# A change to a kernel

A Trainium2 kernel in raw Bass for eight cores. Each change is traced through the code before it is run; then its result is given, and at the end why.

## The inputs

From the reference program:

~~~python
kernel_name = 'mk_prb_d1_jaxref_2048_1bb340'
def setup_inputs(seed: int = 0):
    np.random.seed(seed)
    _w = jnp.asarray
    def _L0_attn_setup():
        import jax, jax.numpy as jnp
        import numpy as np
        D_MODEL = 2048
        B, L = (4, 2048)
        def _dwconv(x, w, b):
            y = jax.lax.conv_general_dilated(x, w, window_strides=(1,), padding=[(2, 0)], feature_group_count=x.shape[1], dimension_numbers=('NCH', 'OIH', 'NCH'))
            return y + b[None, :, None]
        key = jax.random.key(seed)
        ks = jax.random.split(key, 12)
        D = D_MODEL
        s = 0.02
        inp = {'u': jax.random.normal(ks[0], (B, L, D), jnp.float32), 'Wq': jax.random.normal(ks[1], (D, D), jnp.float32) * s, 'bq': jnp.zeros((D,), jnp.float32), 'Wk': jax.random.normal(ks[2], (D, D), jnp.float32) * s, 'bk': jnp.zeros((D,), jnp.float32), 'Wv': jax.random.normal(ks[3], (D, D), jnp.float32) * s, 'bv': jnp.zeros((D,), jnp.float32), 'convq_w': jax.random.normal(ks[4], (D, 1, 3), jnp.float32) * 0.5, 'convq_b': jnp.zeros((D,), jnp.float32), 'convk_w': jax.random.normal(ks[5], (D, 1, 3), jnp.float32) * 0.5, 'convk_b': jnp.zeros((D,), jnp.float32), 'ssm_kernel': jax.random.normal(ks[6], (D, L), jnp.float32) * 0.01, 'D_skip': jax.random.normal(ks[7], (D,), jnp.float32), 'Wo': jax.random.normal(ks[8], (D, D), jnp.float32) * s, 'bo': jnp.zeros((D,), jnp.float32)}
        return inp
    _L0_attn_in = _L0_attn_setup()
    def _L0_ffn_setup():
        import jax, jax.numpy as jnp
        import numpy as np
        D_MODEL = 2048
        D_FF = 8192
        BATCH = 4
        SEQ = 2048
        MAX_EXP = 4
        NUM_BITS = 8
        C_CHUNKS = 2
        SCALE = 0.1
        def _pow2_ternary(key, out_dim, in_dim, max_exp):
            k1, k2 = jax.random.split(key)
            t = jax.random.randint(k1, (out_dim, in_dim), -1, 2).astype(jnp.float32)
            e = jax.random.randint(k2, (out_dim, in_dim), 0, max_exp + 1).astype(jnp.float32)
            return t * jnp.exp2(-e)
        def _lookup_act(h):
            total_bits = NUM_BITS * C_CHUNKS
            qmax = 2 ** (total_bits - 1) - 1
            qmin = -2 ** (total_bits - 1)
            q = jnp.clip(jnp.round(h / SCALE), qmin, qmax)
            return jax.nn.gelu(q * SCALE)
        key = jax.random.key(seed)
        kx, k1, k2 = jax.random.split(key, 3)
        x = jax.random.normal(kx, (BATCH, SEQ, D_MODEL), dtype=jnp.float32)
        W1 = _pow2_ternary(k1, D_FF, D_MODEL, MAX_EXP)
        W2 = _pow2_ternary(k2, D_MODEL, D_FF, MAX_EXP)
        return {'x': x, 'W1': W1, 'W2': W2}
    _L0_ffn_in = _L0_ffn_setup()
    _d = {
        "L0_attn_u": _L0_attn_in["u"],
        "L0_attn_Wq": _L0_attn_in["Wq"],
        "L0_attn_bq": _L0_attn_in["bq"],
        "L0_attn_Wk": _L0_attn_in["Wk"],
        "L0_attn_bk": _L0_attn_in["bk"],
        "L0_attn_Wv": _L0_attn_in["Wv"],
        "L0_attn_bv": _L0_attn_in["bv"],
        "L0_attn_convq_w": _L0_attn_in["convq_w"],
        "L0_attn_convq_b": _L0_attn_in["convq_b"],
        "L0_attn_convk_w": _L0_attn_in["convk_w"],
        "L0_attn_convk_b": _L0_attn_in["convk_b"],
        "L0_attn_ssm_kernel": _L0_attn_in["ssm_kernel"],
        "L0_attn_D_skip": _L0_attn_in["D_skip"],
        "L0_attn_Wo": _L0_attn_in["Wo"],
        "L0_attn_bo": _L0_attn_in["bo"],
        "L0_ffn_W1": _L0_ffn_in["W1"],
        "L0_ffn_W2": _L0_ffn_in["W2"],
    }
    _x0 = _d["L0_attn_u"]
    _d["L0_attn_u"] = jax.random.normal(jax.random.fold_in(jax.random.key(seed), 1), (2, 4096, 2048), dtype=_x0.dtype)
    del _x0
    return _d
~~~

## The kernel

This version passes the check below. Parts that the changes do not touch are left out, as marked.

~~~python
import numpy as np
from contextlib import ExitStack
import concourse.bass as bass
import concourse.mybir as mybir
from concourse.bass_utils import run_bass_kernel_spmd
F32 = mybir.dt.float32
BF16 = mybir.dt.bfloat16
I16 = mybir.dt.int16
AF = mybir.ActivationFunctionType
OP = mybir.AluOpType
NCORES = 8
B, L, D, DFF, KLEN = 2, 4096, 2048, 8192, 2048
CPB = NCORES // B
NOWN = L // CPB
NT = 25
HIST = KLEN + 1
EC = D // 128
FC = DFF // 128
BL = 512
NB = (NOWN + KLEN) // BL
NW = NB - 1
GR = 4
GS = D // GR
MAGIC = 12582912.0
ROWS_B = 32
SEGS = [(0, 342, 0), (342, 684, 0), (684, 1025, 0), (1025, 1537, 1),
        (1537, 2049, 1), (2049, 2561, 2), (2561, 3073, 2)]
V_BQ, V_BK, V_BV, V_CQ, V_CK, V_CQB, V_CKB, V_VALID, V_ZMASK = (
    0, 16, 32, 48, 96, 144, 160, 176, 180)
NVEC = 184
HU = 1024
def make_tables():
    n = np.arange(256, dtype=np.float64)[:, None] + 0.5
    k = np.arange(256, dtype=np.float64)[None, :]
    dc = np.cos(np.pi * (2 * k + 1) / 512 * n)
    ds = -np.sin(np.pi * (2 * k + 1) / 512 * n)
    nh, kh = n[:128], k[:, :128]
    soc = np.cos(np.pi * (2 * kh + 1) / 256 * nh)
    sos = -np.sin(np.pi * (2 * kh + 1) / 256 * nh)
    sec = np.cos(np.pi * kh / 128 * nh)
# ... lines 41 to 43 left out
    for t in (dc, ds):
        for kt in range(2):
            for o in range(2):
                tiles.append(t[kt * 128:(kt + 1) * 128, o * 128:(o + 1) * 128])
    tiles += [soc, sos, sec, ses]
    for t in (dc, ds):
        for o in range(2):
            tiles.append(t[255:127:-1, o * 128:(o + 1) * 128])
    fwd = np.concatenate(tiles, axis=1).astype(np.float32)
    p = 512 + np.arange(512, dtype=np.float64)[None, :]
    kk = np.arange(128, dtype=np.float64)[:, None]
    inv = []
    for th in (2 * np.pi * (2 * kk + 1) / 1024, 2 * np.pi * (2 * (kk + 128) + 1) / 1024,
               2 * np.pi * (4 * kk + 2) / 1024, 2 * np.pi * kk / 256):
        inv.append(2.0 / 1024 * np.cos(th * (p + 1)))
        inv.append(-2.0 / 1024 * np.sin(th * (p + 1)))
    inv[6][0, :] = 1.0 / 1024
    inv[7][0, :] = (1.0 / 1024) * (-1.0) ** p[0]
    return fwd, np.concatenate(inv, axis=1).astype(np.float32)
T_DC, T_DS, T_SOC, T_SOS, T_SEC, T_SES, T_DCR, T_DSR = 0, 4, 8, 9, 10, 11, 12, 14
def row_layout(w):
    r = w.shape[0] // 128
    return np.ascontiguousarray(
        w.reshape(r, 128, 2, 8, 128).transpose(0, 2, 4, 3, 1).reshape(r, 2, 128, HU))
# ... lines 68 to 80 left out
    def cols(v):
        return v.reshape(16, 128).T
    cq, ck = f["L0_attn_convq_w"][:, 0, :], f["L0_attn_convk_w"][:, 0, :]
    vecs = np.concatenate(
        [cols(f["L0_attn_bq"]), cols(f["L0_attn_bk"]), cols(f["L0_attn_bv"])]
        + [cols(cq[:, j]) for j in range(3)] + [cols(ck[:, j]) for j in range(3)]
        + [cols(f["L0_attn_convq_b"]), cols(f["L0_attn_convk_b"])], axis=1)
# ... lines 88 to 106 left out
        src = max(t0 - HIST, 0)
# ... lines 108 to 121 left out
def build_nc():
    nc = bass.Bass("TRN2", target_bir_lowering=False)
    def din(name, shape):
        return nc.dram_tensor(name, list(shape), F32, kind="ExternalInput").ap()
    x_slab = din("x_slab", (NT * 128, D))
# ... lines 127 to 136 left out
    out = nc.dram_tensor("out", [NOWN, D], F32, kind="ExternalOutput").ap()
    kvw_sp = nc.dram_tensor("kvw_sp", [D, 2 * NW * BL], BF16, kind="Internal").ap()
    khat_sp = nc.dram_tensor("khat_sp", [GR, 9, 128, 4, GS], BF16, kind="Internal").ap()
    kvt_sp = nc.dram_tensor("kvt_sp", [5, 128, 10 * GS], BF16, kind="Internal").ap()
    a_sp = nc.dram_tensor("a_sp", [ROWS_B, 128, NOWN], BF16, kind="Internal").ap()
    with ExitStack() as S:
        def sem(name):
            return S.enter_context(nc.semaphore(name))
        def alloc(stack, name, cols, dt=BF16, **kw):
            return stack.enter_context(nc.sbuf_tensor("sb_" + name, [128, cols], dt, **kw))
        psum = S.enter_context(nc.psum_tensor("ps", [128, 4096], F32))
        def bank(i):
            return psum[:, 512 * i:512 * (i + 1)]
        vecs = alloc(S, "vecs", NVEC, F32)
# ... lines 151 to 157 left out
        SK = ExitStack()
# ... lines 159 to 162 left out
        KR = 5
        kst = [kvw[2][:, (4 + i) * GS:(5 + i) * GS] for i in range(KR)]
        dskb = kvw[2][0:1, 9 * GS:10 * GS]
        SA = ExitStack()
        high = alloc(SA, "high", 8 * 2050)
        hist3 = [t.rearrange("p (h t) -> p h t", h=8) for t in (low, high)]
        ring_a = ring + [ub[i].bitcast(BF16) for i in range(2)] + [
            alloc(SA, f"ringa{i}", HU) for i in range(2)]
        kp = [alloc(SA, f"kp{i}", 3076) for i in range(2)]
        vv = [alloc(SA, f"vv{i}", 3072) for i in range(2)]
        ident = alloc(SA, "ident", 128)
        bkg = alloc(SA, "bkg", 48, F32)
        bvg = alloc(SA, "bvg", 48, F32)
        st6 = [alloc(SA, f"st6{i}", 24, F32) for i in range(2)]
        NM = 4
        mvs = [alloc(SA, f"mvs{i}", 4, F32) for i in range(NM)]
        SL = ExitStack()
        xt = [alloc(SL, f"xt{i}", D, F32)[:, :] for i in range(3)]
        xt += [kvw[i].bitcast(F32)[:, 0:D] for i in range(2)]
        NX = len(xt)
        xnb = [alloc(SL, f"xnb{i}", D) for i in range(2)]
# ... lines 184 to 190 left out
        SB = ExitStack()
# ... lines 192 to 204 left out
        def prod_part(g, m, c):
            if c == 0 and g % 2 == 1:
                return pr1[:, 2 * m * GS:2 * (m + 1) * GS]
            return pr[:, (8 * m + 2 * c) * GS:(8 * m + 2 * c + 2) * GS]
# ... lines 209 to 222 left out
        for ec in range(16):
            units += [(d_wk[ec, 0], 4 * ec % 8), (d_wk[ec, 1], (4 * ec + 1) % 8),
                      (d_wv[ec, 0], (4 * ec + 2) % 8), (d_wv[ec, 1], (4 * ec + 3) % 8)]
        UB = len(units)
# ... lines 227 to 231 left out
        UD = len(units)
# ... lines 233 to 235 left out
        nload, before, seen = [], [], {}
        for i, (_, slot) in enumerate(units):
            phys = slot if slot < 4 else (slot if i < UB else slot + 4)
            nload.append(seen.get(phys, (0, None))[0] + 1)
            before.append(seen.get(phys, (0, None))[1])
            seen[phys] = (nload[i], i)
        def unit_tile(i):
            slot = units[i][1]
            return ring_a[slot] if i < UB else ring_d[slot]
        s_w = [sem(f"s_w{i}") for i in range(12)]
        def unit_sem(i):
            slot = units[i][1]
            return s_w[slot if slot < 4 else (slot if i < UB else slot + 4)]
        s_wu, s_wd = sem("s_wu"), sem("s_wd")
        s_vec, s_tab, s_idt, s_invt = sem("s_vec"), sem("s_tab"), sem("s_idt"), sem("s_invt")
        s_x = [sem(f"s_x{i}") for i in range(NX)]
        s_ln, s_rcp, s_rstd, s_nrm = sem("s_ln"), sem("s_rcp"), sem("s_rstd"), sem("s_nrm")
        s_tp, s_eva, s_evd = sem("s_tp"), sem("s_eva"), sem("s_evd")
        s_bias = sem("s_bias")
        s_kvmm, s_kvev = sem("s_kvmm"), sem("s_kvev")
        s_pad, s_dv, s_conv, s_kv, s_win = (
            sem("s_pad"), sem("s_dv"), sem("s_conv"), sem("s_kv"), sem("s_win"))
        s_kvst = sem("s_kvst")
        s_raw = sem("s_raw")
# ... lines 260 to 264 left out
        s_xmm, s_xev, s_kh, s_kh3 = sem("s_xmm"), sem("s_xev"), [sem("s_kh0"), sem("s_kh1")], sem("s_kh3")
        s_ta, s_tb, s_tc, s_td, s_p = sem("s_ta"), sem("s_tb"), sem("s_tc"), sem("s_td"), sem("s_p")
        s_imm, s_y2 = sem("s_imm"), sem("s_y2")
        s_qmm, s_qev, s_qa, s_q = sem("s_qmm"), sem("s_qev"), sem("s_qa"), sem("s_q")
        s_bq = sem("s_bq")
        s_fmm, s_fq, s_fz, s_gelu = sem("s_fmm"), sem("s_fq"), sem("s_fz"), sem("s_gelu")
        s_ast = [sem("s_ast0"), sem("s_ast1")]
        s_ald = sem("s_ald")
        s_bo = sem("s_bo")
        s_xr = [sem(f"s_xr{i}") for i in range(8)]
        s_dmm, s_xb, s_ob = sem("s_dmm"), sem("s_xb"), sem("s_ob")
        s_ost = [sem(f"s_ost{i}") for i in range(8)]
        tiles_of_seg = [3, 6, 8, 12, 16, 20, 24]
        pend = [(ec, kv, sg) for sg in range(7) for ec in range(2) for kv in range(2)]
        after_tile = []
        for k in range(NT):
            got = []
            while pend and len(got) < 2 and tiles_of_seg[pend[0][2]] <= k - 1:
                got.append(pend.pop(0))
            after_tile.append(got)
        after_tile[-1] += pend
        start_jobs = [j for got in after_tile for j in got]
        main_jobs = [(ec, kv, sg) for ec in range(2, 16) for kv in range(2) for sg in range(7)]
        akv = start_jobs + main_jobs
        aidx = {j: n for n, j in enumerate(akv)}
        kv_need = [1 + max(n for j, n in aidx.items() if j[0] == ec) for ec in range(16)]
        kjobs = [(g, j) for g in range(GR) for j in range(4)]
        NK = 8 * len(kjobs)
        kev_of = (1, 2, 3, 4, 5, 6, 8, 10)
        kev_entry = (1, 2, 3, 4, 5, 6, 7, 9, 10)
        entry_row = (0, 1, 2, 3, 4, 5, 6, 8, 7)
        ab_count = [n + sum(j == 0 for _, j in kjobs[:n]) for n in range(17)]
        def kst_free(E, e):
            if e >= KR:
                E.wait_ge(s_kst[e % KR], 16 * (e // KR))
        def seg_cols(sg, kv):
            s, e, _ = SEGS[sg]
            return (max(s, 1) if kv else s), e
        def unit_free(i):
            if i % 2 == 0:
                return s_wu, i // 2 + 1
            if i < UB:
                return s_kvmm, aidx[(i // 4, i // 2 % 2, 6)] + 1
            if i < UD:
                kind, r = jobs[(i - UB) // 2]
                return (s_qmm, 3 * r + 3) if kind == "Q" else (s_fmm, ftile[(r, 1)] + 1)
            p, q = (i - UD) // 40, (i - UD) % 40 // 2
            return (s_dmm, 8 * p + 8) if q == 19 else (s_wd, 19 * p + q + 1)
        def put_tokens(copy, half, k):
            src = bank(4 + 2 * (k % 2) + half).bitcast(BF16).rearrange("p (h t) -> p h t", h=8)
            h0, h1 = 8 * half, 8 * half + 8
            if k == 0:
                return copy(hist3[half][:, :, 0:1], src[:, :, 127:128])
            if k <= 16:
                last = copy(hist3[half][:, :, 128 * k - 127:128 * k + 1], src)
                if k == 16:
                    last = copy(own3[:, h0:h1, 0:2], src[:, :, 126:128])
                return last
            o = 2 + 128 * (k - 17)
            return copy(own3[:, h0:h1, o:o + 128], src)
        def seg_tokens(sg, kv, h):
            s, e = seg_cols(sg, kv)
            if s >= HIST:
                return own3[:, h, s - 2047:e - 2047]
            return hist3[h // 8][:, h % 8, s:e]
        arrive = [(n, (n - 3) % 3, "ahead") for n in range(3, 8)]
        arrive += [(n, n, "transpose") for n in range(3)]
# ... lines 332 to 340 left out
        frows = [r for kind, r in jobs if kind == "F"]
        ftile = {(r, tj): 2 * n + tj for n, r in enumerate(frows) for tj in range(2)}
        jt = [(kind, r, x) for kind, r in jobs for x in range(3 if kind == "Q" else 2)]
        jt_of = {t: n for n, t in enumerate(jt)}
        QSPAN = [(0, 342), (342, 684), (684, 1026)]
        def row_bank(t):
            return bank(jt_of[t] % 3)
        def inv_step(s):
            if s >= 4 and s % 4 < 2:
                return s // 4 - 1, s % 4
            return None
        def step_tiles(s):
            tiles = [("F", 2 * s, 0), ("F", 2 * s, 1), ("F", 2 * s + 1, 0), ("F", 2 * s + 1, 1)]
            nx = [3, 3, 2, 3] if s == 0 else [0, 0, 0, 3]
            if s + 1 < 16:
                tiles += [("Q", s + 1, x) for x in range(3)]
                nx += [2, 2, 3]
            return list(zip(tiles, nx if s + 2 < 16 else [0] * 7))
        blk = S.enter_context(nc.Block())
        @blk.gpsimd
        def _(E):
            E.dma_start(out=ident[:, :], in_=d_ident[:, :]).then_inc(s_idt, 16)
            def unit(i):
                if before[i] is not None:
                    E.wait_ge(*unit_free(before[i]))
                if i == UD + 4:
                    E.wait_ge(s_fmm, 2 * FC)
                E.dma_start(out=unit_tile(i)[:, :], in_=units[i][0]).then_inc(unit_sem(i), 16)
            def ssm_load(n):
                g, j = kjobs[n]
                if n >= 1:
                    E.wait_ge(s_fold, n)
                E.dma_start(out=raw, in_=d_ssm[g, j]).then_inc(s_raw, 16)
                if j == 0:
                    E.dma_start(out=dskb, in_=d_dskip[g]).then_inc(s_dsk, 16)
            for i in range(8):
                unit(i)
            E.wait_ge(s_nrm, 16)
            E.dma_start(out=fwdk[:, :], in_=d_fwd[:, :]).then_inc(s_tab, 16)
            ssm_load(0)
            nk = 1
            for pair in range(4, 32):
                if nk < 16 and 7 * (pair - 7) > 8 * (nk - 2) + 3:
                    ssm_load(nk)
                    nk += 1
                unit(2 * pair)
                unit(2 * pair + 1)
            for i in range(UB, len(units)):
                if i == UB + 12:
                    E.wait_ge(s_win, 16)
                    E.dma_start(out=invt[:, :], in_=d_inv[:, :]).then_inc(s_invt, 16)
                unit(i)
        @blk.sync
        def _(E):
            def x_tile(k):
                if k >= NX:
                    E.wait_ge(s_nrm, k - NX + 1)
                E.dma_start(out=xt[k % NX], in_=x_slab[k * 128:(k + 1) * 128, :]
                            ).then_inc(s_x[k % NX], 16)
            x_tile(0)
            E.dma_start(out=vecs[:, :], in_=d_vecs[:, :]).then_inc(s_vec, 16)
            for k in range(1, NT):
                x_tile(k)
            def kv_store(ec):
                E.wait_ge(s_win, ec + 1)
                E.dma_start(out=kvw_sp[ec * 128:(ec + 1) * 128, :], in_=wout[:, :]
                            ).then_inc(s_kvst, 16)
            def khat_store(m):
                n, r = m // 8, m % 8
                g, j = kjobs[n]
                for x in {6: (6,), 7: (7, 8)}.get(r, (r,)):
                    e = 9 * n + x
                    E.wait_ge(s_kev, 10 * n + kev_entry[x])
                    E.dma_start(out=khat_sp[g, entry_row[x], :, 3 - j, :], in_=kst[e % KR]
                                ).then_inc(s_kst[e % KR], 16)
            def transposed(n, home):
                g, i = n // 4, n % 4
                E.wait_ge(s_kvst, 16 * min(4 * (g + 1), 16))
                for w in range(NW):
                    for t in range(2):
# ... lines 421 to 433 left out
            def ahead(n):
                if n < 6:
                    E.wait_ge(s_kmm, NK)
                    E.wait_ge(s_kev, 160)
                    for x in range(KR):
                        E.wait_ge(s_kst[x], 16 * len(range(x, 144, KR)))
                else:
                    E.wait_ge(s_kvt[n - 6], 16)
                transposed(n, (n - 3) % 3)
            def put_by(n):
                E.wait_ge(s_kvw[(n - 3) % 3], ahead_at[n])
                E.dma_start(out=kvt_sp[n - 3], in_=kvw[(n - 3) % 3][:, :]).then_inc(s_kvt[n - 3], 16)
            def first(n):
                E.wait_ge(s_kvt[(3, 4, 2)[n]], 16)
                transposed(n, n)
            def later(n):
                done = n - 3
                step = 4 * (done // 4) + (1, 1, 2, 3)[done % 4]
                E.wait_ge(s_xmm, 10 * (step + 1))
                if n < 8:
                    E.wait_ge(s_kvt[n - 3], 16)
                    E.dma_start(out=kvw[n % 3][:, :], in_=kvt_sp[n - 3]).then_inc(s_kvw[n % 3], 16)
                else:
                    transposed(n, n % 3)
            for idx in range(len(main_jobs)):
                if idx < NK:
                    khat_store(idx)
# ... lines 461 to 474 left out
                    ahead(6)
                    put_by(5)
                elif (ec, t) == (13, 12):
                    ahead(7)
                    put_by(6)
                elif (ec, t) == (14, 4):
                    put_by(7)
                    first(0)
                elif (ec, t) == (14, 12):
                    first(1)
                elif (ec, t) == (15, 4):
                    first(2)
            E.wait_ge(s_kvmm, 14 * 16)
            for s in range(2):
                E.dma_start(out=kh[s].rearrange("p (r d) -> p r d", r=2),
                            in_=khat_sp[0, 2 * s:2 * s + 2].rearrange("r p j d -> p r (j d)")
                            ).then_inc(s_kh[s], 16)
            kv_store(15)
            for n in range(3, 16):
                later(n)
            E.wait_ge(s_y2, 32)
            E.wait_ge(s_imm, 32)
            E.wait_ge(s_gelu, 2 * ROWS_B)
            for i in range(2):
                E.wait_ge(s_ast[i], 16 * ROWS_B // 2)
# ... lines 500 to 504 left out
            for p in range(4):
                for tc in range(8):
                    if p >= 1:
                        E.wait_ge(s_ost[tc], 16 * p)
                    r0 = 127 + HIST + tc * 128
                    E.dma_start(out=xo[tc], in_=x_slab[r0:r0 + 128, p * 512:(p + 1) * 512]
                                ).then_inc(s_xr[tc], 16)
                for tc in range(8):
                    E.wait_ge(s_ob, 8 * p + tc + 1)
                    E.dma_start(out=out[tc * 128:(tc + 1) * 128, p * 512:(p + 1) * 512],
                                in_=xo[tc]).then_inc(s_ost[tc], 16)
            for tc in range(8):
                E.wait_ge(s_ost[tc], 16 * 4)
        @blk.tensor
        def _(E):
            def transposes(k):
                E.wait_ge(s_nrm, k + 1)
                for h in range(2):
                    if k >= 2:
                        E.wait_ge(s_eva if h == 0 else s_evd, k - 1)
                    dst = bank(4 + 2 * (k % 2) + h).bitcast(BF16)
                    for i in range(8):
                        c = (8 * h + i) * 128
                        tr = E.transpose(dst[:, i * 128:(i + 1) * 128],
                                         xnb[k % 2][:, c:c + 128], ident[:, :])
                    tr.then_inc(s_tp, 1)
            def kv_job(job):
                ec, kv, sg = job
                n = aidx[job]
                u = 4 * ec + 2 * kv
                s, e = seg_cols(sg, kv)
                if n >= 4:
                    E.wait_ge(s_kvev, n - 3)
                for h in range(16):
                    if h % 8 == 0:
                        E.wait_ge(unit_sem(u + h // 8), 16 * nload[u + h // 8])
                    mm = E.matmul(bank(n % 4)[:, :e - s],
                                  unit_tile(u + h // 8)[:, (h % 8) * 128:(h % 8 + 1) * 128],
                                  seg_tokens(sg, kv, h), start=(h == 0), stop=(h == 15))
                    if sg == 6 and h == 7:
                        mm.then_inc(s_wu, 1)
                mm.then_inc(s_kvmm, 1)
            def table(i):
                return fwdk[:, i * 128:(i + 1) * 128]
            def ssm_result(m):
                n, r = m // 8, m % 8
                if r == 0:
                    E.wait_ge(s_fold, n + 1)
                fo = fold[n % 2]
                a, b, c, d, sec, sos, soc, ses = (fo[:, q * GS:(q + 1) * GS] for q in range(8))
                terms = [[(T_DC, c), (T_DCR, d)], [(T_DS, a), (T_DSR, b)],
                         [(T_DC + 1, c), (T_DCR + 1, d)], [(T_DS + 1, a), (T_DSR + 1, b)],
                         [(T_SOC, soc)], [(T_SOS, sos)], [(T_SEC, sec)], [(T_SES, ses)]][r]
                if m >= 4:
                    E.wait_ge(s_kev, 10 * ((m - 4) // 8) + kev_of[(m - 4) % 8])
                for x, (t, src) in enumerate(terms):
                    mm = E.matmul(bank(4 + m % 4), table(t), src,
                                  start=(x == 0), stop=(x == len(terms) - 1))
                mm.then_inc(s_kmm, 1)
            E.wait_ge(s_idt, 16)
            for k in range(NT):
                transposes(k)
                for job in after_tile[k]:
                    need = tiles_of_seg[job[2]] + 1
                    E.wait_ge(s_eva, need)
                    E.wait_ge(s_evd, need)
                    kv_job(job)
            E.wait_ge(s_eva, NT)
            E.wait_ge(s_evd, NT)
            E.wait_ge(s_tab, 16)
            for idx, job in enumerate(main_jobs):
                kv_job(job)
                if idx < NK:
                    ssm_result(idx)
            def row_tile(t):
# ... lines 580 to 590 left out
                for h in range(16):
                    if h % 8 == 0 and x == 0:
                        E.wait_ge(unit_sem(u + h // 8), 16 * nload[u + h // 8])
                    mm = E.matmul(row_bank(t)[:, :e - s],
                                  unit_tile(u + h // 8)[:, (h % 8) * 128:(h % 8 + 1) * 128],
                                  own3[:, h, s:e], start=(h == 0), stop=(h == 15))
                    if last and h == 7:
                        mm.then_inc(s_wu, 1)
                mm.then_inc(s_qmm if kind == "Q" else s_fmm, 1)
            def forward(m):
                s, r, w = m // 10, m % 10 // NW, m % NW
                g, c = s // 4, s % 4
                if w == 0:
                    n = 4 * g + (r if c < 2 else c)
                    E.wait_ge(s_kvw[n % 3], landed[n])
                if m >= 3:
                    E.wait_ge(s_xev, m - 2)
                if c < 2:
                    src = kvw[(4 * g + r) % 3]
                    base = T_DC if r == 0 else T_DS
                    terms = [(base + 2 * t + c, src[:, (2 * w + t) * GS:(2 * w + t + 1) * GS])
                             for t in range(2)]
                else:
                    src = kvw[(4 * g + c) % 3]
                    base = T_SOC if c == 2 else T_SEC
                    terms = [(base + r, src[:, (2 * w + r) * GS:(2 * w + r + 1) * GS])]
                for x, (t, rhs) in enumerate(terms):
                    mm = E.matmul(bank(3 + m % 3), table(t), rhs,
                                  start=(x == 0), stop=(x == len(terms) - 1))
                mm.then_inc(s_xmm, 1)
            def inverse(g, m, h):
                n = 8 * g + 4 * m + h
                if n == 0:
                    E.wait_ge(s_invt, 16)
                if h == 0:
                    E.wait_ge(s_p, 2 * (4 * g + 3) + m + 1)
                if n >= 2:
                    E.wait_ge(s_y2, n - 1)
                for i in range(8):
                    part = prod_part(g, m, i // 2)
                    o = i % 2 * GS + h * 128
                    mm = E.matmul(bank(6 + n % 2), part[:, o:o + 128],
                                  invt[:, i * 512:(i + 1) * 512],
                                  start=(i == 0), stop=(i == 7))
                mm.then_inc(s_imm, 1)
            E.wait_ge(s_kvev, 14 * 16)
            E.wait_ge(s_kev, 160)
            for i in range(3):
                forward(i)
            m = 3
            for x in range(3):
                row_tile(("Q", 0, x))
                for _ in range(3):
                    forward(m)
                    m += 1
            for s in range(16):
                for i, (t, nx) in enumerate(step_tiles(s)):
                    row_tile(t)
                    if inv_step(s) and i < 4:
                        inverse(*inv_step(s), i)
                    for _ in range(nx):
                        forward(m)
                        m += 1
            for i, (kind, r) in enumerate(cjobs):
                for x in range(2):
                    row_tile((kind, r, x))
# ... lines 657 to 660 left out
            for p in range(4):
                for q in range(20):
                    us = [UD + 40 * p + 2 * q, UD + 40 * p + 2 * q + 1]
                    for u in us:
                        E.wait_ge(unit_sem(u), 16 * nload[u])
                    if p == 0 and q == 4:
                        E.wait_ge(s_ald, 16 * ROWS_B)
                        E.wait_ge(s_gelu, 2 * FC)
                    for tc in range(8):
# ... lines 670 to 674 left out
                        for x in range(4):
# ... lines 676 to 681 left out
                            mm = E.matmul(bank(tc), lhs,
                                          unit_tile(us[x // 2])[:, (x % 2) * 512:(x % 2 + 1) * 512],
                                          start=(ch == 0), stop=(ch == 79))
                            if tc == 7 and x == 1:
                                mm.then_inc(s_wu, 1)
                        if q == 19:
                            mm.then_inc(s_dmm, 1)
                        elif tc == 7:
                            mm.then_inc(s_wd, 1)
        @blk.scalar
        def _(E):
            def normalize(k):
                mv = mvs[k % NM]
                E.wait_ge(s_rcp, k + 1)
                if k >= 2:
                    E.wait_ge(s_tp, 2 * (k - 1))
                E.activation(mv[:, 2:3], mv[:, 2:3], AF.Sqrt).then_inc(s_rstd, 1)
                E.wait_ge(s_rstd, 2 * k + 1)
                E.activation(mv[:, 3:4], mv[:, 0:1], AF.Copy, scale=mv[:, 2:3]
                             ).then_inc(s_rstd, 1)
                E.wait_ge(s_rstd, 2 * k + 2)
                E.activation(xnb[k % 2][:, :], xt[k % NX], AF.Identity,
                             bias=mv[:, 3:4], scale=mv[:, 2:3]).then_inc(s_nrm, 1)
            def place(k):
                E.wait_ge(s_tp, 2 * k + 1)
                put_tokens(E.copy, 0, k).then_inc(s_eva, 1)
            def kv_out(job):
                ec, kv, sg = job
                n = aidx[job]
                g = SEGS[sg][2]
                s, e = seg_cols(sg, kv)
                E.wait_ge(s_kvmm, n + 1)
                if ec >= 2 and sg == 0:
                    E.wait_ge(s_conv if kv == 0 else s_kv, ec - 1)
                if kv == 0:
                    dst, bias = kp[ec % 2][:, 1 + s:1 + e], bkg
                else:
                    dst, bias = vv[ec % 2][:, s - 1:e - 1], bvg
                E.activation(dst, bank(n % 4)[:, :e - s], AF.Identity,
                             bias=bias[:, g * 16 + ec:g * 16 + ec + 1], scale=1.0
                             ).then_inc(s_kvev, 1)
            normalize(0)
            E.wait_ge(s_bias, 6)
            for k in range(NT):
                if k + 1 < NT:
                    normalize(k + 1)
                if k >= 1:
                    for job in after_tile[k - 1]:
                        kv_out(job)
                place(k)
            for job in after_tile[NT - 1]:
                kv_out(job)
            def ssm_out(m):
                n, r = m // 8, m % 8
                src = bank(4 + m % 4)
                zm = vecs[:, V_ZMASK:V_ZMASK + 1]
                E.wait_ge(s_kmm, m + 1)
                if r < 7:
                    e = 9 * n + r
                    kst_free(E, e)
                    E.copy(kst[e % KR], src).then_inc(s_kev, 1)
                if r == 6:
                    kst_free(E, e + 1)
                    E.activation(kst[(e + 1) % KR], src, AF.Copy, scale=zm).then_inc(s_kev, 1)
                if r == 7:
                    e = 9 * n + 7
                    E.wait_ge(s_kev, 10 * n + 8)
                    E.copy(kst[e % KR][0:1, :], src[0:1, :]).then_inc(s_kev, 1)
                    kst_free(E, e + 1)
                    E.activation(kst[(e + 1) % KR], src, AF.Copy, scale=zm).then_inc(s_kev, 1)
            for idx, job in enumerate(main_jobs):
                kv_out(job)
                if idx < NK:
                    ssm_out(idx)
            def q_out(r, x):
                s, e = QSPAN[x]
                src = row_bank(("Q", r, x))
                if x == 0:
                    if r >= 1:
# ... lines 761 to 765 left out
                def tap(j):
                    return vecs[:, V_CQ + 16 * j + r:V_CQ + 16 * j + r + 1]
                for j in range(2):
                    E.activation(aj[j][:, s:e], src[:, :e - s], AF.Copy, scale=tap(j))
                lo = s
                if x == 0:
                    for t in range(2):
                        E.activation(aj[2][:, 2 + t:3 + t], src[:, 2 + t:3 + t], AF.Identity,
                                     bias=bqt[:, 16 * t + r:16 * t + r + 1], scale=tap(2))
                    lo = 4
                E.activation(aj[2][:, lo:e], src[:, lo - s:e - s], AF.Identity,
                             bias=bqt[:, 32 + r:33 + r], scale=tap(2)).then_inc(s_qev, 1)
            def khat_load(s):
                g, c = s // 4, s % 4
                if s == 2:
                    for x in range(KR):
                        E.wait_ge(s_kst[x], 16 * len(range(x, 144, KR)))
                E.dma_start(out=kh[s % 2].rearrange("p (r d) -> p r d", r=2),
                            in_=khat_sp[g, 2 * c:2 * c + 2].rearrange("r p j d -> p r (j d)")
                            ).then_inc(s_kh[s % 2], 16)
                if c == 3:
                    E.dma_start(out=kh3[:, :], in_=khat_sp[g, 8].rearrange("p j d -> p (j d)")
                                ).then_inc(s_kh3, 16)
            def x_out(m):
                s, i = m // 10, m % 10
                if i == 0 and s >= 2:
                    E.wait_ge(s_tb, 2 * (s - 1))
                    khat_load(s)
                E.wait_ge(s_xmm, m + 1)
                E.copy(xc[s % 2][:, i * GS:(i + 1) * GS], bank(3 + m % 3)).then_inc(s_xev, 1)
            def gelu(r, tj):
                n = ftile[(r, tj)]
                E.wait_ge(s_fz, n + 1)
                if tj == 0 and 2 <= r < ROWS_B:
                    E.wait_ge(s_ast[r % 2], 16 * (r // 2))
                if r == ROWS_B and tj == 0:
                    E.wait_ge(s_xmm, 160)
                    E.wait_ge(s_p, 32)
                dst = ast[r % 2] if r < ROWS_B else arow[r]
                q = ub[n % 2].bitcast(I16).rearrange("p (n two) -> p n two", two=2)[:, :, 0]
                E.activation(dst[:, tj * 512:(tj + 1) * 512], q, AF.Gelu_apprx_tanh,
                             scale=0.1).then_inc(s_gelu, 1)
                if r < ROWS_B and tj == 1:
                    E.wait_ge(s_gelu, n + 1)
                    E.dma_start(out=a_sp[r], in_=ast[r % 2][:, :]).then_inc(s_ast[r % 2], 16)
# ... lines 811 to 818 left out
            for s in range(16):
                due = {1: [(2 * s, 0)], 2: [(2 * s, 1)], 3: [(2 * s + 1, 0)], 4: [(2 * s + 1, 1)]}
                for i, ((kind, r, x), nx) in enumerate(step_tiles(s)):
                    if kind == "Q":
                        q_out(r, x)
                    for _ in range(nx):
                        x_out(m)
                        m += 1
                    for t in due.get(i, []):
                        gelu(*t)
                if s == 15:
                    gelu(2 * s + 1, 1)
            for kind, r in cjobs:
                gelu(r, 0)
                gelu(r, 1)
        @blk.vector
        def _(E):
            E.wait_ge(s_vec, 16)
            for g in range(3):
                v = vecs[:, V_VALID + g:V_VALID + g + 1]
                E.tensor_scalar(bkg[:, g * 16:(g + 1) * 16], vecs[:, V_BK:V_BK + 16], v, None,
                                OP.mult).then_inc(s_bias, 1)
                E.tensor_scalar(bvg[:, g * 16:(g + 1) * 16], vecs[:, V_BV:V_BV + 16], v, None,
                                OP.mult).then_inc(s_bias, 1)
            for i in range(2):
                E.memset(kp[i][:, 0:1], 0.0).then_inc(s_pad, 1)
            def stats(k):
                st, mv, x = st6[k % 2], mvs[k % NM], xt[k % NX]
                E.wait_ge(s_x[k % NX], 16 * (k // NX + 1))
                if k >= NM:
                    E.wait_ge(s_nrm, k - NM + 1)
                for i in range(4):
                    b = E.bn_stats(st[:, 6 * i:6 * i + 6], x[:, 512 * i:512 * (i + 1)])
                b.then_inc(s_ln, 1)
                E.wait_ge(s_ln, 3 * k + 1)
                E.bn_aggr(mv[:, 0:2], st[:, :]).then_inc(s_ln, 1)
                E.wait_ge(s_ln, 3 * k + 2)
                E.tensor_scalar(mv[:, 1:2], mv[:, 1:2], 1e-5, None, OP.add)
                E.tensor_scalar(mv[:, 0:1], mv[:, 0:1], -1.0, None, OP.mult).then_inc(s_ln, 1)
                E.wait_ge(s_ln, 3 * k + 3)
                E.reciprocal(mv[:, 2:3], mv[:, 1:2]).then_inc(s_rcp, 1)
            def place(k):
                E.wait_ge(s_tp, 2 * k + 2)
                put_tokens(E.tensor_copy, 1, k).then_inc(s_evd, 1)
            stats(0)
            stats(1)
            for k in range(NT):
                if k + 2 < NT:
                    stats(k + 2)
                place(k)
            def bq(j):
                return bqt[:, 16 * j:16 * (j + 1)]
            def cq(j):
                return vecs[:, V_CQ + 16 * j:V_CQ + 16 * (j + 1)]
            vb = vecs[:, V_VALID + 1:V_VALID + 2]
            E.tensor_add(bq(2), cq(0), cq(1)).then_inc(s_bq, 1)
            E.wait_ge(s_bq, 1)
            E.scalar_tensor_tensor(bq(0), bq(2), vb, cq(2), OP.mult, OP.add)
            E.scalar_tensor_tensor(bq(1), cq(0), vb, cq(1), OP.mult, OP.add).then_inc(s_bq, 1)
            E.wait_ge(s_bq, 2)
            E.tensor_add(bq(2), bq(2), cq(2))
            E.tensor_add(bq(1), bq(1), cq(2)).then_inc(s_bq, 1)
            E.wait_ge(s_bq, 3)
            for j in range(3):
                E.tensor_mul(bq(j), bq(j), vecs[:, V_BQ:V_BQ + 16]).then_inc(s_bq, 1)
            E.wait_ge(s_bq, 6)
            E.tensor_add(bq(0), bq(0), vecs[:, V_CQB:V_CQB + 16]).then_inc(s_bq, 1)
            for j in range(1, 3):
                last = E.tensor_add(bq(j), bq(j), vecs[:, V_CQB:V_CQB + 16])
            last.then_inc(s_bq, 1)
            n_dv = [0]
            def kv_tile(ec):
                n = n_dv[0]
                k, v = kp[ec % 2], vv[ec % 2]
                def vec(j):
                    return vecs[:, V_CK + 16 * j + ec:V_CK + 16 * j + ec + 1]
                E.wait_ge(s_kvev, kv_need[ec])
                if ec == 0:
                    E.wait_ge(s_pad, 2)
                    E.wait_ge(s_nrm, NT)
                    E.wait_ge(s_tp, 2 * NT)
                E.tensor_scalar(k[:, 1:2], k[:, 1:2], vecs[:, V_VALID + 3:V_VALID + 4], None,
                                OP.mult).then_inc(s_dv, 1)
                if ec >= 1:
                    E.wait_ge(s_win, ec)
                E.tensor_scalar(t1[:, :], k[:, 2:3074], vec(2),
                                vecs[:, V_CKB + ec:V_CKB + ec + 1], OP.mult, OP.add
                                ).then_inc(s_dv, 1)
                E.wait_ge(s_dv, n + 2)
# ... lines 908 to 936 left out
            def ssm_fold(n):
# ... lines 938 to 940 left out
                if n < 2:
                    E.wait_ge(s_nrm, NT)
                if j == 0:
                    E.wait_ge(s_dsk, 16 * (g + 1))
# ... lines 945 to 948 left out
                H = 2 * GS
# ... lines 950 to 967 left out
            def q_tile(r):
                q = qy[:, r * NOWN:(r + 1) * NOWN]
                E.wait_ge(s_qev, 3 * (r + 1))
                E.tensor_add(q, aj[2][:, 2:1026], aj[1][:, 1:1025]).then_inc(s_qa, 1)
                E.wait_ge(s_qa, r + 1)
                E.tensor_add(q, q, aj[0][:, 0:1024]).then_inc(s_q, 1)
            def ffn_tile(r, tj):
                n = ftile[(r, tj)]
                u = ub[n % 2]
                E.wait_ge(s_fmm, n + 1)
                if n >= 2:
                    E.wait_ge(s_gelu, n - 1)
                E.tensor_scalar(u[:, :], row_bank(("F", r, tj)), 10.0, 32767.0, OP.mult, OP.min
                                ).then_inc(s_fq, 1)
                E.wait_ge(s_fq, n + 1)
                E.tensor_scalar(u[:, :], u[:, :], -32768.0, MAGIC, OP.max, OP.add
                                ).then_inc(s_fz, 1)
            ta3 = ta.rearrange("p (r d) -> p r d", r=2)
            tb3 = tb.rearrange("p (r d) -> p r d", r=2)
            def multiply(s, m):
# ... lines 988 to 991 left out
                W = 4 * GS
# ... lines 993 to 1025 left out
            def y2(g, m, h):
                n = 8 * g + 4 * m + h
                q = qy[:, (4 * g + h) * NOWN + m * 512:(4 * g + h) * NOWN + (m + 1) * 512]
                E.wait_ge(s_imm, n + 1)
                E.wait_ge(s_q, 4 * g + h + 1)
                E.tensor_mul(q, bank(6 + n % 2), q).then_inc(s_y2, 1)
# ... lines 1032 to 1067 left out
def kernel(**inputs):
    in_maps = prepare_in_maps(inputs)
    nc = build_nc()
    res = run_bass_kernel_spmd(nc, in_maps, core_ids=list(range(NCORES)))
    out = np.empty((B, L, D), dtype=np.float32)
    for c in range(NCORES):
        b = c // CPB
        t0 = NOWN * (c % CPB)
        out[b, t0:t0 + NOWN, :] = res.results[c]["out"]
    return out
~~~

## The check

Each version is built for the chip and then run in the instruction-level simulator with its race detector on. The run must end, and the outputs must be finite and agree with the reference within bounds. A version can fail by a data race, a semaphore race, a deadlock, NaN or inf, wrong values, a read of memory that it has not written, or a refusal by the build. The simulator fills memory that was never written with NaN and refuses most reads of bytes that still belong to an earlier tile.

## Change 1, to the kernel above

~~~diff
--- before.py
+++ after.py
@@ -25,6 +25,9 @@
 ROWS_B = 32
 SEGS = [(0, 342, 0), (342, 684, 0), (684, 1025, 0), (1025, 1537, 1),
         (1537, 2049, 1), (2049, 2561, 2), (2561, 3073, 2)]
+NSEG = len(SEGS)
+SEGS += [(0, 129, 0), (129, 257, 0)]
+SEGS += [(s, s + 256, (s - 1) // 1024) for s in range(257, 3073, 256)]
 V_BQ, V_BK, V_BV, V_CQ, V_CK, V_CQB, V_CKB, V_VALID, V_ZMASK = (
     0, 16, 32, 48, 96, 144, 160, 176, 180)
 NVEC = 184
@@ -274,17 +277,19 @@
         s_xr = [sem(f"s_xr{i}") for i in range(8)]
         s_dmm, s_xb, s_ob = sem("s_dmm"), sem("s_xb"), sem("s_ob")
         s_ost = [sem(f"s_ost{i}") for i in range(8)]
-        tiles_of_seg = [3, 6, 8, 12, 16, 20, 24]
-        pend = [(ec, kv, sg) for sg in range(7) for ec in range(2) for kv in range(2)]
-        after_tile = []
+        last_seg = [len(SEGS) - 1 if ec < 2 else NSEG - 1 for ec in range(16)]
+        tiles_of_seg = [(e + 126) // 128 for _, e, _ in SEGS]
+        start_jobs = [(ec, kv, sg) for sg in range(NSEG, len(SEGS))
+                      for ec in range(2) for kv in range(2)]
+        after_tile, done = [], 0
         for k in range(NT):
-            got = []
-            while pend and len(got) < 2 and tiles_of_seg[pend[0][2]] <= k - 1:
-                got.append(pend.pop(0))
-            after_tile.append(got)
-        after_tile[-1] += pend
-        start_jobs = [j for got in after_tile for j in got]
-        main_jobs = [(ec, kv, sg) for ec in range(2, 16) for kv in range(2) for sg in range(7)]
+            got = {0: 0, 1: 2, 2: 4, 3: 2, 4: 1}.get(k, 2)
+            got = got if k + 1 < NT else len(start_jobs) - done
+            after_tile.append(start_jobs[done:done + got])
+            done += got
+        for k, got in enumerate(after_tile):
+            assert all(tiles_of_seg[j[2]] <= k for j in got)
+        main_jobs = [(ec, kv, sg) for ec in range(2, 16) for kv in range(2) for sg in range(NSEG)]
         akv = start_jobs + main_jobs
         aidx = {j: n for n, j in enumerate(akv)}
         kv_need = [1 + max(n for j, n in aidx.items() if j[0] == ec) for ec in range(16)]
@@ -304,7 +309,7 @@
             if i % 2 == 0:
                 return s_wu, i // 2 + 1
             if i < UB:
-                return s_kvmm, aidx[(i // 4, i // 2 % 2, 6)] + 1
+                return s_kvmm, aidx[(i // 4, i // 2 % 2, last_seg[i // 4])] + 1
             if i < UD:
                 kind, r = jobs[(i - UB) // 2]
                 return (s_qmm, 3 * r + 3) if kind == "Q" else (s_fmm, ftile[(r, 1)] + 1)
@@ -314,7 +319,7 @@
             src = bank(4 + 2 * (k % 2) + half).bitcast(BF16).rearrange("p (h t) -> p h t", h=8)
             h0, h1 = 8 * half, 8 * half + 8
             if k == 0:
-                return copy(hist3[half][:, :, 0:1], src[:, :, 127:128])
+                return copy(hist3[half][:, :, 0:1], src[:, :, 0:1])
             if k <= 16:
                 last = copy(hist3[half][:, :, 128 * k - 127:128 * k + 1], src)
                 if k == 16:
@@ -397,9 +402,14 @@
                     E.wait_ge(s_nrm, k - NX + 1)
                 E.dma_start(out=xt[k % NX], in_=x_slab[k * 128:(k + 1) * 128, :]
                             ).then_inc(s_x[k % NX], 16)
-            x_tile(0)
+            E.dma_start(out=xt[0][0:1, :], in_=x_slab[127:128, :]).then_inc(s_x[0], 16)
+            x_tile(1)
             E.dma_start(out=vecs[:, :], in_=d_vecs[:, :]).then_inc(s_vec, 16)
-            for k in range(1, NT):
+            x_tile(2)
+            E.wait_ge(s_w[1], 16)
+            x_tile(3)
+            E.wait_ge(s_w[3], 16)
+            for k in range(4, NT):
                 x_tile(k)
             def kv_store(ec):
                 E.wait_ge(s_win, ec + 1)
@@ -484,7 +494,7 @@
                     first(1)
                 elif (ec, t) == (15, 4):
                     first(2)
-            E.wait_ge(s_kvmm, 14 * 16)
+            E.wait_ge(s_kvmm, len(akv))
             for s in range(2):
                 E.dma_start(out=kh[s].rearrange("p (r d) -> p r d", r=2),
                             in_=khat_sp[0, 2 * s:2 * s + 2].rearrange("r p j d -> p r (j d)")
@@ -523,10 +533,11 @@
                     if k >= 2:
                         E.wait_ge(s_eva if h == 0 else s_evd, k - 1)
                     dst = bank(4 + 2 * (k % 2) + h).bitcast(BF16)
+                    rows = 1 if k == 0 else 128
                     for i in range(8):
                         c = (8 * h + i) * 128
-                        tr = E.transpose(dst[:, i * 128:(i + 1) * 128],
-                                         xnb[k % 2][:, c:c + 128], ident[:, :])
+                        tr = E.transpose(dst[:, i * 128:i * 128 + rows],
+                                         xnb[k % 2][0:rows, c:c + 128], ident[0:rows, 0:rows])
                     tr.then_inc(s_tp, 1)
             def kv_job(job):
                 ec, kv, sg = job
@@ -541,7 +552,7 @@
                     mm = E.matmul(bank(n % 4)[:, :e - s],
                                   unit_tile(u + h // 8)[:, (h % 8) * 128:(h % 8 + 1) * 128],
                                   seg_tokens(sg, kv, h), start=(h == 0), stop=(h == 15))
-                    if sg == 6 and h == 7:
+                    if sg == last_seg[ec] and h == 7:
                         mm.then_inc(s_wu, 1)
                 mm.then_inc(s_kvmm, 1)
             def table(i):
@@ -633,7 +644,7 @@
                                   invt[:, i * 512:(i + 1) * 512],
                                   start=(i == 0), stop=(i == 7))
                 mm.then_inc(s_imm, 1)
-            E.wait_ge(s_kvev, 14 * 16)
+            E.wait_ge(s_kvev, len(akv))
             E.wait_ge(s_kev, 160)
             for i in range(3):
                 forward(i)
@@ -691,7 +702,8 @@
         @blk.scalar
         def _(E):
             def normalize(k):
-                mv = mvs[k % NM]
+                rows = 1 if k == 0 else 128
+                mv = mvs[k % NM][0:rows, :]
                 E.wait_ge(s_rcp, k + 1)
                 if k >= 2:
                     E.wait_ge(s_tp, 2 * (k - 1))
@@ -700,7 +712,7 @@
                 E.activation(mv[:, 3:4], mv[:, 0:1], AF.Copy, scale=mv[:, 2:3]
                              ).then_inc(s_rstd, 1)
                 E.wait_ge(s_rstd, 2 * k + 2)
-                E.activation(xnb[k % 2][:, :], xt[k % NX], AF.Identity,
+                E.activation(xnb[k % 2][0:rows, :], xt[k % NX][0:rows, :], AF.Identity,
                              bias=mv[:, 3:4], scale=mv[:, 2:3]).then_inc(s_nrm, 1)
             def place(k):
                 E.wait_ge(s_tp, 2 * k + 1)
@@ -721,14 +733,17 @@
                              bias=bias[:, g * 16 + ec:g * 16 + ec + 1], scale=1.0
                              ).then_inc(s_kvev, 1)
             normalize(0)
+            normalize(1)
             E.wait_ge(s_bias, 6)
             for k in range(NT):
-                if k + 1 < NT:
+                if 5 <= k < NT - 1:
                     normalize(k + 1)
                 if k >= 1:
                     for job in after_tile[k - 1]:
                         kv_out(job)
                 place(k)
+                if 1 <= k < 5:
+                    normalize(k + 1)
             for job in after_tile[NT - 1]:
                 kv_out(job)
             def ssm_out(m):
@@ -833,17 +848,9 @@
                 gelu(r, 1)
         @blk.vector
         def _(E):
-            E.wait_ge(s_vec, 16)
-            for g in range(3):
-                v = vecs[:, V_VALID + g:V_VALID + g + 1]
-                E.tensor_scalar(bkg[:, g * 16:(g + 1) * 16], vecs[:, V_BK:V_BK + 16], v, None,
-                                OP.mult).then_inc(s_bias, 1)
-                E.tensor_scalar(bvg[:, g * 16:(g + 1) * 16], vecs[:, V_BV:V_BV + 16], v, None,
-                                OP.mult).then_inc(s_bias, 1)
-            for i in range(2):
-                E.memset(kp[i][:, 0:1], 0.0).then_inc(s_pad, 1)
             def stats(k):
-                st, mv, x = st6[k % 2], mvs[k % NM], xt[k % NX]
+                rows = 1 if k == 0 else 128
+                st, mv, x = st6[k % 2][0:rows, :], mvs[k % NM][0:rows, :], xt[k % NX][0:rows, :]
                 E.wait_ge(s_x[k % NX], 16 * (k // NX + 1))
                 if k >= NM:
                     E.wait_ge(s_nrm, k - NM + 1)
@@ -851,7 +858,7 @@
                     b = E.bn_stats(st[:, 6 * i:6 * i + 6], x[:, 512 * i:512 * (i + 1)])
                 b.then_inc(s_ln, 1)
                 E.wait_ge(s_ln, 3 * k + 1)
-                E.bn_aggr(mv[:, 0:2], st[:, :]).then_inc(s_ln, 1)
+                E.bn_aggr(mv[:, 0:2], st).then_inc(s_ln, 1)
                 E.wait_ge(s_ln, 3 * k + 2)
                 E.tensor_scalar(mv[:, 1:2], mv[:, 1:2], 1e-5, None, OP.add)
                 E.tensor_scalar(mv[:, 0:1], mv[:, 0:1], -1.0, None, OP.mult).then_inc(s_ln, 1)
@@ -862,9 +869,23 @@
                 put_tokens(E.tensor_copy, 1, k).then_inc(s_evd, 1)
             stats(0)
             stats(1)
-            for k in range(NT):
-                if k + 2 < NT:
-                    stats(k + 2)
+            E.wait_ge(s_vec, 16)
+            for g in range(3):
+                v = vecs[:, V_VALID + g:V_VALID + g + 1]
+                E.tensor_scalar(bkg[:, g * 16:(g + 1) * 16], vecs[:, V_BK:V_BK + 16], v, None,
+                                OP.mult).then_inc(s_bias, 1)
+                E.tensor_scalar(bvg[:, g * 16:(g + 1) * 16], vecs[:, V_BV:V_BV + 16], v, None,
+                                OP.mult).then_inc(s_bias, 1)
+            for i in range(2):
+                E.memset(kp[i][:, 0:1], 0.0).then_inc(s_pad, 1)
+            place(0)
+            place(1)
+            stats(2)
+            due = 3
+            for k in range(2, NT):
+                while due < min(NT, k + (2 if k < 5 else 3)):
+                    stats(due)
+                    due += 1
                 place(k)
             def bq(j):
                 return bqt[:, 16 * j:16 * (j + 1)]
~~~

### Trace

1. The hunks, in order.
 - SEGS gains (0,129,0), (129,257,0) and eleven 256-column segments from 257 to 3073. NSEG is 7.
 - last_seg, tiles_of_seg, start_jobs, after_tile and main_jobs are rebuilt.
 - unit_free uses last_seg.
 - put_tokens(0) reads PSUM column 0 instead of 127.
 - Sync loads one row of tile 0, reorders the loads, and adds waits on s_w[1] and s_w[3].
 - s_kvmm and s_kvev totals become len(akv).
 - Transposes, normalize and stats use one row at k = 0.
 - kv_job signals s_wu at last_seg.
 - Scalar calls normalize(1) early and moves normalize(2..5) after place(1..4).
 - Vector moves the bias block after stats(1) and reorders stats and place.

2. Segments. range(257, 3073, 256) gives 257, 513, ..., 2817, which is 11 values ending at 3073. With the two others there are 13, indices 7 to 19. The groups (s-1)//1024 are 0 for 257 to 769, 1 for 1025 to 1793 and 2 for 2049 to 2817. The old boundaries were 1025 and 2049, so they match. No segment straddles column 2049 = HIST, so seg_tokens picks hist3 or own3 wholly. For kv = 1 the first segment is 1 to 129. For 2049, own3 columns 2 to 258 are written by tile 17 at o = 2. These agree.

3. tiles_of_seg = (e+126)//128. e=129 gives 1; 257 gives 2; 513 gives 4; 769 gives 6; 1025 gives 8; 3073 gives 24. Tile k writes up to column 128k, exclusive end 128k+1, so e=129 needs tile 1: exact. For the seven main entries the values are unused before all tiles are placed.

4. Schedule. There are 13·4 = 52 start jobs. The got values: k=0:0, 1:2, 2:4, 3:2, 4:1, then 2 for k=5..23 (38), a sum of 47, and 5 at k=24. Jobs 0 to 3 need tile 1, 4 to 7 tile 2, 8 to 11 tile 4, 12 to 15 tile 6.
 - after_tile[1] is jobs 0-1; [2] is 2-5, needing at most 2; [3] is 6-7, needing 2; [4] is job 8, needing 4.
 - [5] is 9-10, needing 4; [6] is 11-12, where 12 needs 6; [7] is 13-14.
 - Generally job 4i needs 2i. after_tile[k] for k≥5 ends at job 2k, which needs 2·(2k//4) ≤ k. The assertion holds.

5. Does PE's wait deadlock? At k, PE does transposes(k) and then waits for s_eva and s_evd ≥ need+1, with need ≤ k, so it may wait for place(k). On scalar, iteration k runs the kv_out jobs of after_tile[k-1], then place(k), then normalize for k<5.
 - k=1: PE needs s_nrm 2. Scalar does normalize(0), normalize(1), the s_bias wait, place(0), place(1), normalize(2). place(1) needs s_tp 3, from transposes(1). The jobs then run.
 - k=2: transposes(2) needs s_nrm 3 from normalize(2). That waits s_rcp 3 and s_tp 2, available. transposes(2) waits s_eva 1, and s_evd 1 from vector place(0).
 - after_tile[2] has four jobs, n=2..5. n=4 waits s_kvev 1 and n=5 waits 2. Scalar at k=2 has emitted kv_out for jobs 0-1, which need s_kvmm 2, before place(2). PE waits s_eva 3 for job 4 (need 2), and place(2) needs s_tp 5, issued already. No cycle.
 - normalize(3) comes after place(2); scalar k=3 does kv_out jobs 2 to 5 and place(3), which needs transposes(3). Those need s_nrm 4, issued earlier. At after_tile[3], jobs 6-7 wait s_kvev 3 and 4, available from k=3's kv_outs.
 - k=5: job 9 waits s_kvev 6. Scalar at k=5 does normalize(6) first, which needs s_tp 2·4=8 (done) and s_rcp 7. The last batch, five jobs at k=24, has n=47..51; n=51 waits s_kvev 48, which is kv_out of job 47. That follows place(24), and PE's job 47 is issued before it. Closed.

6. Vector ordering against scalar. The s_bias wait by scalar follows normalize(1), which needs s_rcp 2 from stats(1). Vector does stats(0), stats(1), the bias block, place(0), place(1), stats(2), then k=2 with due < min(25,4): stats(3), place(2). k=3 gives stats(4), place(3); k=4 stats(5), place(4); k=5 due < 8: stats 6 and 7, place(5); k=6 stats 8; k=22 reaches stats(24).
 stats(7) at k=5 waits s_nrm ≥ 7-4+1 = 4, and stats(4) waits s_nrm 1. At k=6 stats(8) waits s_nrm 5, which needs normalize(4), after place(3). stats(7)'s x needs s_x[2] at 32, and x_tile(7) needs s_nrm 3. In general stats(k+2) before place(k) waits s_nrm k-1, and x_tile(k+2) waits s_nrm k-2. normalize(k-2) is not behind place(k). Place(1) on vector before stats(2): s_tp 4 needs s_nrm 2, from stats(1). No cycle.

7. st6 reuse: k%2, with stats(k+2) on the same engine behind s_ln waits. bn_stats(2) overwrites st6[0] after bn_aggr(0), whose s_ln was awaited. At the later stats, rows rise from 1 to 128. mvs[0] at k=4 waits s_nrm 1. Fine.

8. One-row tile 0. DMA writes xt[0][0:1] from row 127, s_x[0] +16; x_tile(0) is gone, so s_x[0] counts 16·(0+1). Row 127 holds t0-HIST, formerly column 127 of the transpose. A [1,1] identity with a K=1 input yields dst [128,1] at column i·128; put_tokens reads src[:, :, 0:1] of h=8 by t=128, the same columns. Adjacent unwritten PSUM is not read. But is the transpose legal for a one-element bf16 output?

9. The Trainium skill's PSUM page states that a PE transpose of 2-byte elements writes two slots at a time as one 4-byte word, and that a last slot without a partner is paired with zero. So column i·128+1 becomes zero, at an aligned word; nothing reads it before tile 2 rewrites the bank in full. Value correct. The operand partitions, xnb[0][0:1], start at 0; ident[0:1,0:1] starts at 0. Closed.

10. The unread rest of xnb[0] rows 1 to 127 is first written by normalize(2), whose wait s_tp 2 covers transposes(0). Good. xt[0] rows 1 to 127 are rewritten by x_tile(5), which waits s_nrm 1. Good. Is out's later x_slab read untouched? Yes.

11. Sync's waits on s_w[1] and s_w[3]. gpsimd loads units 0 to 7 without waits, since before is None. Slots for ec=0 are 0..3 and for ec=1 are 4..7, so s_w[1] reaches 16 from unit 1 and s_w[3] from unit 3. The next increment of s_w[1] is from unit 9 and needs unit 1 freed, by s_kvmm of (0,0,19). That lies after tile 24's placement, so it needs x tiles to be loaded after Sync's wait. A semaphore race would need the second increment to come before the wait; the data chain orders it. ring_a[4:6] alias ub, unchanged.

12. Units and frees. unit_free for even i is s_wu ≥ i//2+1, in (ec,kv) order. s_wu increments fall at sg == 19 for ec<2: the last four start jobs are (0,0),(0,1),(1,0),(1,1), giving s_wu 1..4 in order. At main jobs sg==6 continues 5 onward. For odd, s_kvmm aidx of (ec,kv,19)+1 is 49..52. unit(8), with before 0, waits s_wu 1: its matmul h=7 of the last job for u=0. Right.
 gpsimd now waits in the pair loop after s_nrm 16 and ssm_load(0), which is before these. kst and raw wait only on listed semaphores; raw lies in omitted lines, and its aliasing is unchanged here.

13. Jobs counts: akv is 52+196 = 248. Formerly 28+196 = 224 = 14·16, matching the replaced constants. Are other literals of s_kvmm or s_kvev left? main jobs in kv_out use n from aidx. kv_tile uses kv_need: for ec 0 the last is job (0,1,19), n=49, so 50; ec 1 gives 52. The printed Sync lines 461-474 are left out; shown ones key on (ec, t). PSUM bank n%4 spans 256 columns, under 512. kp destination 1+s:1+e and vv s-1:e-1 cover 0..3072.

14. In the start phase, do banks 0-3 and transposes' banks 4-7 meet? Bank n%4 versus 4 to 7: disjoint. ssm_result uses banks 4+ only after s_eva and s_evd reach NT. Main job 0 has n=52, bank 0, awaiting s_kvev 49: bank reuse by n-4. Good.

15. kp and vv writes for ec 0 and 1 start early and alias no xt buffer by declared names; kv_tile waits s_pad, signalled by the moved memsets. xt[3] and xt[4] are kvw[0:2], loaded at x_tile(3), (4) without aliasing changes. Does any reader of vecs lose its s_vec wait? Vector still waits before the bias block; scalar's vecs reads follow s_bias or later. stats use no vecs. Scalar's taps come much later.

16. own3 and hist readers: a job with need tile 16 (e=2049) reads hist3 up to 2049; tile 16 writes 1921 to 2049, and s_eva 17 is awaited. At k == 16, two copies with the increment on the last follow the same engine's order; engine-attached completion in strict FIFO was so before.

17. Scalar in-place chain at mv one row: Sqrt, Copy with scale pointer [1,1], Identity bias mv[0:1,3:4], with s_rstd waits 2k+1 and 2k+2. normalize(1) gives s_rstd 3, 4 after normalize(0)'s 1, 2. normalize order is 0 to 24 with k=5 after place(4) and k=6 in iteration 5: complete. The mvs[0:rows, :] views keep partitions together.

18. Weighing: nothing printed breaks. The riskiest new access is the one-row transpose read at column 0; `src[:, :, 0:1]` with `dst[:, i * 128:i * 128 + rows]` closes it. The added Sync waits are closed by unit 9's dependence on start job (0,0,19) and unit 11's on (0,1,19). The remaining doubt is the left-out lines and the builder's view of a 1-wide transpose. The forecast is a pass.

Verdict before the run: it passes the check (chance of passing: 83 in 100).

### Result

The version passed the check.

## Why change 1 passed

A near version failed with a data race:

~~~text
RaceCondition: Single-core race (core 0)
WRITE(sb_kh0) without proper synchronization with prior op READ(sb_high) which is PE instruction #4350, but this WRITE is only synchronized with PE instructions through #4336. The current op is SDMA packets on HWDGE queue of SP (qSPDynamicHW) engines 0,1,2,3,4,5,6,7,8,9,10,11,12,13,14,15 (#270 on engine 0).
Prior Instruction I-7021 :  PE Matmult out=[dt.float32@ps_set+1024:[[4096, 128], [1, 342]]] in=[dt.bfloat16@sb_high_set+10250:[[16400, 128], [1, 342]], dt.bfloat16@sb_ub1_set+640:[[1024, 128], [1, 128]]] start_tensor_calc=False stop_tensor_calc=False tile_size=(128, 128) tile_position=(0, 0) 
[cut]
~~~

From that version to this one:

~~~diff
--- before.py
+++ after.py
@@ -495,5 +495,5 @@
                 elif (ec, t) == (15, 4):
                     first(2)
-            E.wait_ge(s_kvmm, 14 * 16)
+            E.wait_ge(s_kvmm, len(akv))
             for s in range(2):
                 E.dma_start(out=kh[s].rearrange("p (r d) -> p r d", r=2),
@@ -645,5 +645,5 @@
                                   start=(i == 0), stop=(i == 7))
                 mm.then_inc(s_imm, 1)
-            E.wait_ge(s_kvev, 14 * 16)
+            E.wait_ge(s_kvev, len(akv))
             E.wait_ge(s_kev, 160)
             for i in range(3):
@@ -882,8 +882,9 @@
             place(1)
             stats(2)
-            stats(3)
+            due = 3
             for k in range(2, NT):
-                if k + 2 < NT:
-                    stats(k + 2)
+                while due < min(NT, k + (2 if k < 5 else 3)):
+                    stats(due)
+                    due += 1
                 place(k)
             def bq(j):
~~~

The change raises the K/V job count from 28 + 196 = 224 to 52 + 196 = 248. It could most easily have broken at the two end-of-phase waits that held `14 * 16` = 224.

On Sync, `E.wait_ge(s_kvmm, len(akv))` stands before the loads into `kh[s]`. The near version's message shows that `sb_kh0` overlaps `sb_high`. It had kept 224 there, and its race names a matmul reading `sb_high_set+10250`, which is 5·2050: h = 13, starting at column 0 and 342 wide. The bank at element 1024 is bank 2 and the weight tile is `ub[1]`, so the job is likely (15, 0, 0), n = 52 + 182 = 234.

PE order was known only through #4336, 14 instructions earlier, which is where job 233 ends. That likely comes from the `s_win` chain, since `kv_need[14]` is 234. Jobs 234 to 247 had no ordering. 248 covers them all.

On PE, `E.wait_ge(s_kvev, len(akv))` lets Scalar finish reading before `forward(0)` takes bank 3, which job 247 used. A job's own wait covers only count 244. That second hazard with 224 was not run alone.

The rule, from the code and the message: a wait on a phase's total must count every job of the phase. The near version's third difference only moves `stats` calls relative to `place` calls.

On a chip. No chip run of this version is shown, and a pass in the simulator leaves that open.

The trace in hindsight. The forecast was right. Step 13 decided it: it recounted 248 against 224 and found both constants replaced. It did not say that the Sync wait guards `kh` over the `high` bytes, so the main risk was closed by count alone, and step 18 named the one-row transpose instead.

Step 2 is false: "own3 columns 2 to 258 are written by tile 17". Tile 17 writes 2 to 130 and tile 18 writes 130 to 258; `tiles_of_seg` gives 18 for e = 2305.

Step 5 is false: "needs s_tp 2·4=8". `normalize(6)` waits for 2·(6-1) = 10, which `transposes(4)` supplies.

Step 4's general rules each miss an end: job 0 needs tile 1, not 0, and `after_tile[24]` ends at job 51, not 48; the assertion still holds, since jobs 48 to 51 need tile 24.

Step 13 is false for `kp`: "cover 0..3072" fits the `vv` slices, which run 0:3072, but the `kp` slices run 1:3074, and column 0 of `kp` comes from the memset.

The result settles that the one-wide transpose builds and runs in the simulator.

To carry over. When a change alters how many jobs a phase has, find every wait written as a literal total of that phase, and check that it reaches the last job before memory or PSUM banks used by that phase are reused.
